# A change to a kernel

A Trainium2 kernel in raw Bass. Each change is traced through the code before it is run; then its result is given, and at the end why.

## The kernel

This version passes the check below. Parts that the changes do not touch are left out, as marked.

~~~python
import concourse.bass as bass
from concourse import mybir
from contextlib import ExitStack
F32 = mybir.dt.float32
F32R = mybir.dt.float32r
ACT = mybir.ActivationFunctionType
ALU = mybir.AluOpType
AX = mybir.AxisListType
B, T, C = 2, 2048, 256
H, D = 16, 64
HID = 1024
P = 128
TT = T // P
KC = C // P
QB = 512
NQB = T // QB
TQ = QB // P
NEG = -1.0e30
EPS_RMS, EPS_U, EPS_LN = 1e-5, 1e-6, 1e-5
CQ, CK, CG, CV = 0, D, 2 * D, 2 * D + 1
WCOLS = 3 * D + 2
ONE = WCOLS - 1
R_BIAS, R_SHIFT = D, 96
UNITS = [(qb, kt) for qb in range(NQB) for kt in range(TQ * (qb + 1))]
MAXES = [(qt, kc) for qt in range(TT) for kc in range(qt // TQ + 1)]
NU, NM = len(UNITS), len(MAXES)
LAG = 2
LEAD = 5
PR = 4
NPJ = TT // 2
NTR = 2 * NQB + NQB
NYM = 3
NXT = TT // 2
PAIRS = H // 2
OUTS = NQB * NYM
SOFTPLUS_PARTS = 7
GATE_PARTS = SOFTPLUS_PARTS + 2
GATE = 23
IDENT_MADE = 2
GP_CONSTANTS = 20 + H + 2
BEFORE = 2 * NU
def group_end(qb):
    return sum(1 for qt, _ in MAXES if qt // TQ <= qb)
def segment_steps(main, turned, projected, more, odd, new_x):
    extra = []
    if turned:
# ... lines 47 to 49 left out
        for v, (qt, kc) in enumerate(MAXES):
            qb = qt // TQ
            at = max(0.10 + 0.84 * v / (NM - 1), 0.01 + 0.045 * (2 * qb + 1) + 0.02)
            extra.append((at, ("max", v)))
# ... lines 54 to 63 left out
    if more:
        extra += [(0.60, ("weights",))]
    if main and not odd:
        extra += [(0.12, ("output weights",))]
    extra.sort(key=lambda e: e[0])
    length = [min(TQ, TQ * (qb + 1) - kt) for qb, kt in UNITS]
    steps, done, outs = [], 0, []
    def tile(name, u):
        if u < NU if main else u >= NU:
            steps.append((name, u % NU, not main))
        elif main and turned:
            steps.append((name, u - NU, True))
    if not main:
        steps = [step for _, step in extra]
        if not turned:
            return steps
    for u in range(LEAD if main else NU, NU + LEAD):
        tile("scores", u)
        tile("values", u - LAG)
        qb, kt = UNITS[(u - LAG) % NU]
        if main and u - LAG < NU and kt == TQ * (qb + 1) - 1:
            steps.append(("divide", qb))
            if odd:
                outs += [(u + 1 + i, ("out", qb, i)) for i in range(NYM)]
        done += length[u % NU]
        while outs and outs[0][0] <= u:
            steps.append(outs.pop(0)[1])
        while main and extra and (extra[0][0] * sum(length) <= done or u == NU + LEAD - 1):
            steps.append(extra.pop(0)[1])
    assert not outs
    return steps
def attention(nc, x, wq, wk, wv, wproj, q_rms_w, k_rms_w, omega, u, sum_dram):
    ctx = ExitStack()
    with ctx:
        def sb(name, shape, dt=F32):
            return ctx.enter_context(nc.sbuf_tensor(name, shape, dt))
        def pb(name):
            return ctx.enter_context(nc.psum_tensor(name, [P, 512], F32))
        def sem(name):
            return ctx.enter_context(nc.semaphore(name))
        ident = sb("ident", [P, P])
        ident_r = sb("ident_r", [P, P], F32R)
        mask_kq = sb("mask_kq", [P, P], F32R)
        mask_qk = sb("mask_qk", [P, P], F32R)
# ... lines 108 to 122 left out
        k_ext = [sb(f"k_ext{i}", [P, T], F32R) for i in range(2)]
        q_ext = [sb(f"q_ext{i}", [P, T], F32R) for i in range(2)]
        q_max = [sb(f"q_max{i}", [P, T], F32R) for i in range(2)]
        bias = [sb(f"bias{i}", [P, TT, NQB]) for i in range(2)]
        away = sb("away", [P, TT, NQB])
        key_no = sb("key_no", [P, TT])
        exps = sb("exps", [P, PR, QB])
        y_tok = sb("y_tok", [P, TT, P])
        yt_hi = sb("yt_hi", [P, QB], F32R)
        yt_lo = sb("yt_lo", [P, QB], F32R)
        wp_in = sb("wp_in", [P, C])
        wp_hi = sb("wp_hi", [P, C], F32R)
        wp_lo = sb("wp_lo", [P, C], F32R)
        sumsq = sb("sumsq", [P, 2, TT])
        mean_sq = sb("mean_sq", [P, 2, TT])
        rs = sb("rs", [P, 2, TT])
        power = sb("power", [P, 2 * TT])
        g = sb("g", [P, 10, TT])
        c_hi = sb("c_hi", [P, TT], F32R)
        jc_hi = sb("jc_hi", [P, TT], F32R)
        maxes = sb("maxes", [P, TT, NQB])
        neg_max = sb("neg_max", [P, TT], F32R)
        recip = sb("recip", [P, TQ])
        omega_eff = sb("omega_eff", [P, H])
        slopes = sb("slopes", [P, H])
        u_gate = sb("u_gate", [P, H, D])
        u_norm = sb("u_norm", [P, 2, H])
        half = sb("half", [P, H])
        one = sb("one", [P, KC])
        qk_w = sb("qk_w", [P, D])
        rms_in = sb("rms_in", [P, 2, D])
        ps_s = [pb(f"ps_s{i}") for i in range(2)]
        ps_m = [pb(f"ps_m{i}") for i in range(2)]
        ps_v = pb("ps_v")
        ps_p = pb("ps_p")
        ps_t = pb("ps_t")
        ps_y = pb("ps_y")
        s_par = sem("s_par")
        s_cg = sem("s_cg")
        s_cv = sem("s_cv")
        s_ce = sem("s_ce")
        s_pw = sem("s_pw")
        s_const = sem("s_const")
# ... lines 166 to 171 left out
        wg_done = sem("wg_done")
        w_done = sem("w_done")
        wp_load = sem("wp_load")
        wp_done = sem("wp_done")
        pj_full = sem("pj_full")
        pj_free = sem("pj_free")
        sq_done = sem("sq_done")
        ss_part = sem("ss_part")
        ms_done = sem("ms_done")
        rs_done = sem("rs_done")
        nrm = sem("nrm")
        gate = sem("gate")
        gate_e = sem("gate_e")
        tok_done = sem("tok_done")
        tr_full = sem("tr_full")
        tr_free = sem("tr_free")
        qk_hi = sem("qk_hi")
        dup = [[sem(f"dup{i}{qb}") for qb in range(NQB)] for i in range(2)]
        mx_full = sem("mx_full")
        mx_free = sem("mx_free")
        nm_done = sem("nm_done")
        st_full = sem("st_full")
        ex_done = sem("ex_done")
        pv_done = sem("pv_done")
        rc_done = sem("rc_done")
        y_done = sem("y_done")
        ym_full = sem("ym_full")
        ym_free = sem("ym_free")
        yt_done = sem("yt_done")
        sum_out = sem("sum_out")
        def first_bank(j):
            return (ps_y, ps_v)[j % 2]
        class Segment:
            def __init__(self, main, turned, projected, h_projected, w, h_w, slot, pair=-1, hp=0, ym=0, yt=0, ym_last=0, new_x=False, batch=0):
                self.main, self.turned, self.projected, self.h_projected = main, turned, projected, h_projected
                self.w, self.h_w, self.slot, self.other = w, h_w, slot, 1 - slot
                self.pair, self.hp, self.ym, self.yt, self.ym_last, self.new_x = pair, hp, ym, yt, ym_last, new_x
                self.batch = batch
                self.steps = segment_steps(main is not None, turned is not None, projected is not None,
                                           w is not None, slot == 1, new_x)
            def attended(self, ahead):
                return (self.turned, self.other, self.pair + self.slot) if ahead else (self.main, self.slot, self.pair)
        def over_heads(eng, begin, segment, end):
            begin()
            segment(Segment(None, None, 0, 0, 1, 1, 1))
            segment(Segment(None, 0, 1, 1, 2, 2, 1))
            def pair_of(first, hp, batch):
                g = 2 * (first + hp)
                ym = NXT * (batch + 1) + OUTS * (first + hp)
                yt = NXT * (batch + 1) + NQB * (first + hp)
                h = 2 * hp
                segment(Segment(g, g + 1, g + 2, h + 2, g + 3, h + 3, 0, first + hp, hp, ym, yt, ym, batch=batch))
                return g, h, ym, yt
            for batch in range(B):
# ... lines 226 to 231 left out
                more = batch + 1 < B
                segment(Segment(g + 1, g + 2, g + 3, h + 3, g + 4 if more else None, 0, 1, first + hp, hp, ym, yt, ym, batch=batch))
                hp = PAIRS - 1
                g, ym, yt = g + 2, ym + OUTS, yt + NQB
                if more:
                    segment(Segment(g, g + 1, g + 2, 0, g + 3, 1, 0, first + hp, hp, ym + NXT, yt + NXT, ym, new_x=True, batch=batch))
                    segment(Segment(g + 1, g + 2, g + 3, 1, g + 4, 2, 1, first + hp, hp, ym + NXT, yt + NXT, ym, batch=batch))
                else:
                    segment(Segment(g, g + 1, None, 0, None, 0, 0, first + hp, hp, ym, yt, ym, batch=batch))
                    segment(Segment(g + 1, None, None, 0, None, 0, 1, first + hp, hp, ym, yt, ym, batch=batch))
                end(batch)
        block = ctx.enter_context(nc.Block())
        @block.sync
        def _(sp):
# ... lines 246 to 248 left out
            def load_weights(n, h):
                sp.wait_ge(w_done, 1 + 2 * n)
                for dst, src in ((CQ, wq), (CK, wk), (CV, wv)):
                    sp.dma_start(w_in[:, :, dst:dst + D],
                                 src[:, bass.ds(h * D, D)].rearrange("(k p) d -> p k d", p=P)).then_inc(w_load, 16)
            def load_x_rows(batch, ym, j):
                if j >= 2:
                    sp.wait_ge(ym_full, 1 + ym + j - 1)
                row = batch * T + 2 * j * P
                sp.dma_start(x_rows[j % 2][:], x[row:row + 2 * P, :].rearrange("(t p) c -> p t c", p=P)).then_inc(xr_in[j % 2], 16)
            def load_acc(batch):
                sp.dma_start(acc[:], x[batch * T:(batch + 1) * T, :].rearrange("(t p) c -> p t c", p=P)).then_inc(x_in, 16)
            def begin():
                load_weights(0, 0)
                for j in range(NXT):
                    load_x_rows(0, 0, j)
                load_acc(0)
            def segment(sg):
                if sg.main is not None and sg.slot == 0:
                    sp.wait_ge(wp_done, 1 + 2 * sg.pair)
                    sp.dma_start(wp_in[:], wproj[bass.ds(sg.hp * P, P), :]).then_inc(wp_load, 16)
                if sg.new_x:
                    for j in range(NXT):
                        load_x_rows(1, sg.ym - NXT, j)
                for qc in range(NQB):
                    if sg.turned is not None:
                        n, s = sg.turned, sg.other
                        cols = slice(qc * QB, (qc + 1) * QB)
                        sp.wait_ge(qk_hi, 1 + 2 * NQB * n + 2 * qc + 1)
                        sp.dma_start(k_split[s][0:D, cols].bitcast(F32), k_ext[s][0:D, cols].bitcast(F32)).then_inc(dup[s][qc], 16)
                        sp.wait_ge(qk_hi, 1 + 2 * NQB * n + 2 * qc + 2)
                        sp.dma_start(q_twice[s][0:D, cols].bitcast(F32), q_max[s][0:D, cols].bitcast(F32)).then_inc(dup[s][qc], 16)
                        sp.dma_start(q_twice[s][D:P, cols].bitcast(F32), q_max[s][0:D, cols].bitcast(F32)).then_inc(dup[s][qc], 16)
                if sg.w is not None:
                    load_weights(sg.w, sg.h_w)
            def end(batch):
                for qb in range(NQB):
                    sp.wait_ge(ym_free, 1 + NXT * B + OUTS * PAIRS * (batch + 1) - NYM * (NQB - 1 - qb))
                    sp.dma_start(sum_dram[batch * T + qb * QB:batch * T + (qb + 1) * QB, :].rearrange("(t p) c -> p t c", p=P),
                                 acc[:, qb * TQ:(qb + 1) * TQ, :]).then_inc(sum_out, 16)
                sp.wait_ge(sum_out, 16 * NQB * (batch + 1))
                if batch + 1 < B:
                    load_acc(batch + 1)
            over_heads(sp, begin, segment, end)
        @block.gpsimd
        def _(gp):
            made = [0]
            def link(ins):
                made[0] += 1
                ins.then_inc(s_cg, 1)
                gp.wait_ge(s_cg, made[0])
            gp.sem_inc(w_done, 1)
            gp.sem_inc(wp_done, 1)
            link(nc.gpsimd.memset(ident[:], 0.0))
            link(nc.gpsimd.affine_select(out=ident[:], in_=ident[:], compare_op=ALU.not_equal, fill=1.0, base=0,
                                        pattern=[[-1, P]], channel_multiplier=1))
            assert made[0] == IDENT_MADE
# ... lines 306 to 320 left out
            link(nc.gpsimd.affine_select(out=mask_f[:, 1, :], in_=mask_f[:, 1, :], compare_op=ALU.is_ge, fill=NEG,
                                        base=0, pattern=[[-1, P]], channel_multiplier=1))
            link(nc.gpsimd.memset(k_tok[:, :, R_SHIFT:R_SHIFT + 1], 1.0))
            for r in range(2):
                link(nc.gpsimd.iota(q_tok[:, :, R_BIAS + r:R_BIAS + r + 1], pattern=[[-P, TT], [0, 1]], base=0,
                                   channel_multiplier=-1, allow_small_or_imprecise_dtypes=True))
            link(nc.gpsimd.memset(q_tok[:, :, R_BIAS + 2:R_BIAS + 4], 1.0))
            link(nc.gpsimd.iota(key_no[:], pattern=[[P, TT]], base=0, channel_multiplier=1,
                               allow_small_or_imprecise_dtypes=True))
            link(nc.gpsimd.iota(away[:], pattern=[[P, TT], [-QB, NQB]], base=0, channel_multiplier=1,
                               allow_small_or_imprecise_dtypes=True))
            ytok_rows = y_tok[:].rearrange("p t c -> p (t c)")
            link(nc.gpsimd.iota(ytok_rows[D:D + 2, :], pattern=[[0, NQB], [-1, QB]], base=0, channel_multiplier=0,
                               allow_small_or_imprecise_dtypes=True))
            assert made[0] == GP_CONSTANTS
            gp.wait_ge(s_cv, 2)
            nc.gpsimd.tensor_tensor(u_norm[:, 1, :], u_norm[:, 0, :], half[:], ALU.pow).then_inc(s_pw, 1)
            def split_weights(n):
                gp.wait_ge(w_load, 48 * (n + 1))
                gp.wait_ge(wg_done, n + 2)
                gp.wait_ge(pj_full, 1 + NPJ * n)
                nc.gpsimd.tensor_tensor(w_hi[:], w_in[:], one[:].unsqueeze(2).broadcast_to([P, KC, WCOLS]), ALU.mult).then_inc(w_done, 1)
                gp.wait_ge(w_done, 1 + 2 * n + 1)
                nc.gpsimd.tensor_tensor(w_lo[:], w_in[:], w_hi[:].bitcast(F32), ALU.subtract).then_inc(w_done, 1)
            def begin():
                split_weights(0)
            def segment(sg):
                for step in sg.steps:
                    if step[0] == "weights":
                        split_weights(sg.w)
                    if step[0] == "values in":
                        n = sg.turned
                        gp.wait_ge(pj_free, 1 + NPJ * (n + 1))
                        gp.wait_ge(pv_done, BEFORE + NU * (n - 1))
                        nc.gpsimd.tensor_tensor(values[sg.other][:, :, 0:D], raw[:, :, CV:CV + D],
                                                one[:, 0:1].unsqueeze(2).broadcast_to([P, TT, D]), ALU.mult).then_inc(v_in, 1)
                    if step[0] == "square":
                        n = sg.projected
                        gp.wait_ge(pj_free, 1 + NPJ * (n + 1))
                        if sg.turned is not None:
                            gp.wait_ge(tr_free, 1 + NTR * sg.turned + 2 * NQB)
                        nc.gpsimd.tensor_tensor(k_tok[:, :, 0:D], raw[:, :, CK:CK + D], raw[:, :, CK:CK + D], ALU.mult)
                        nc.gpsimd.tensor_tensor(q_tok[:, :, 0:D], raw[:, :, CQ:CQ + D], raw[:, :, CQ:CQ + D], ALU.mult).then_inc(sq_done, 1)
# ... lines 364 to 369 left out
                    if step[0] == "output weights":
                        gp.wait_ge(wp_load, 16 * (sg.pair + 1))
                        gp.wait_ge(ym_full, 1 + sg.ym_last)
                        nc.gpsimd.tensor_tensor(wp_hi[:], wp_in[:], one[:, 0:1].broadcast_to([P, C]), ALU.mult).then_inc(wp_done, 1)
                        gp.wait_ge(wp_done, 1 + 2 * sg.pair + 1)
                        nc.gpsimd.tensor_tensor(wp_lo[:], wp_in[:], wp_hi[:].bitcast(F32), ALU.subtract).then_inc(wp_done, 1)
            over_heads(gp, begin, segment, lambda batch: None)
        @block.scalar
        def _(act):
# ... lines 379 to 383 left out
            def turn_x(j, ym, bank=ps_y):
                act.wait_ge(ym_full, 1 + ym + j + 1)
                nc.scalar.activation(xt_hi[:, :, j * 2 * P:(j + 1) * 2 * P],
                                     bank[:].rearrange("p (k t) -> p k t", k=KC), ACT.Copy).then_inc(yt_done, 1)
            def begin():
                for j in range(NXT):
                    turn_x(j, 0, first_bank(j))
                act.wait_ge(s_cv, 4)
                nc.scalar.activation(g[:, 1, :], g[:, 0, :], ACT.Exp).then_inc(s_ce, 1)
            def segment(sg):
                for step in sg.steps:
                    if step[0] == "scores":
                        u_ = step[1]
                        n, slot, _ = sg.attended(step[2])
                        qb, kt = UNITS[u_]
                        off = max(0, kt - TQ * qb) * P
                        act.wait_ge(st_full, NU * n + u_ + 1)
                        act.wait_ge(pv_done, BEFORE + NU * n + u_ + 1 - PR)
                        nc.scalar.activation(exps[:, u_ % PR, off:QB], ps_s[u_ % 2][:, off:QB], ACT.Exp,
                                             bias=bias[slot][:, kt, qb:qb + 1]).then_inc(ex_done, 1)
                    if step[0] == "new x":
# ... lines 405 to 417 left out
                    if step[0] == "turn":
                        m, i = sg.turned, step[1]
                        cols = slice((i // 2) * QB, (i // 2 + 1) * QB)
                        dst = (k_ext, q_max)[i % 2][sg.other]
                        act.wait_ge(tr_full, 1 + NTR * m + i + 1)
                        nc.scalar.activation(dst[:, cols], ps_t[:], ACT.Copy).then_inc(qk_hi, 1)
                    if step[0] == "out" and step[2] == 0:
                        qb = step[1]
                        act.wait_ge(ym_full, 1 + sg.ym + NYM * qb + 1)
                        nc.scalar.activation(yt_hi[:], ps_y[:], ACT.Copy).then_inc(yt_done, 1)
            over_heads(act, begin, segment, lambda batch: None)
        @block.vector
        def _(dve):
            def softplus(link, x_ap, out_ap, part):
                e, s, z, p, r = (g[:, i, :] for i in (1, 2, 3, 4, 5))
                if part == 0:
                    link(nc.vector.tensor_scalar(s, e, 2.0, None, ALU.add))
                    link(nc.vector.reciprocal(r, s))
                if part == 1:
                    link(nc.vector.tensor_tensor(s, e, r, ALU.mult))
                    link(nc.vector.tensor_tensor(z, s, s, ALU.mult))
                if part == 2:
                    link(nc.vector.tensor_scalar(p, z, 1.0 / 15, None, ALU.mult))
                for k in {2: (13,), 3: (11, 9), 4: (7, 5), 5: (3,)}.get(part, ()):
                    link(nc.vector.scalar_tensor_tensor(p, p, 1.0 / k, z, ALU.add, ALU.mult))
                if part == 5:
                    link(nc.vector.scalar_tensor_tensor(p, p, 1.0, s, ALU.add, ALU.mult))
                if part == 6:
                    link(nc.vector.tensor_scalar(r, x_ap, 0.0, None, ALU.max))
                    link(nc.vector.scalar_tensor_tensor(out_ap, p, 2.0, r, ALU.mult, ALU.add))
            def turn_x(j, yt, bank=ps_y):
                dve.wait_ge(yt_done, yt + j + 1)
                cols = slice(j * 2 * P, (j + 1) * 2 * P)
                nc.vector.tensor_tensor(xt_lo[:, :, cols], bank[:].rearrange("p (k t) -> p k t", k=KC),
                                        xt_hi[:, :, cols].bitcast(F32), ALU.subtract).then_inc(ym_free, 1)
# ... lines 453 to 456 left out
            def link(ins):
                count[0] += 1
                ins.then_inc(s_cv, 1)
                dve.wait_ge(s_cv, count[0])
# ... lines 461 to 463 left out
            link(nc.vector.tensor_reduce(u_norm[:, 0, :], exps[:, 0:2, :].rearrange("p a (h d) -> p (a h) d", d=D), AX.X, ALU.add))
            link(nc.vector.tensor_scalar(g[:, 6, :], omega_eff[:], 0.0, None, ALU.add))
            link(nc.vector.scalar_tensor_tensor(g[:, 0, :], g[:, 6, :], -1.0, g[:, 6, :], ALU.mult, ALU.min))
            dve.wait_ge(s_ce, 1)
# ... lines 468 to 470 left out
            dve.wait_ge(s_pw, 1)
            link(nc.vector.tensor_scalar(u_norm[:, 0, :], u_norm[:, 1, :], EPS_U, None, ALU.max))
            link(nc.vector.reciprocal(u_norm[:, 1, :], u_norm[:, 0, :]))
            link(nc.vector.tensor_tensor(u_gate[:], u_gate[:], u_norm[:, 1, :].unsqueeze(2).broadcast_to([P, H, D]), ALU.mult))
            link(nc.vector.tensor_scalar(rms_in[:, 1, :], rms_in[:, 1, :], D ** -0.5, None, ALU.mult))
            link(nc.vector.tensor_tensor(u_gate[:], u_gate[:], rms_in[:, 1:2, :].broadcast_to([P, H, D]), ALU.mult))
            link(nc.vector.tensor_tensor(qk_w[:], rms_in[:, 0, :], rms_in[:, 1, :], ALU.mult))
            nc.vector.tensor_copy(ident_r[:], ident[:])
            nc.vector.tensor_copy(mask_kq[:], mask_f[:, 0, :])
            nc.vector.tensor_copy(mask_qk[:], mask_f[:, 1, :])
            rows = y_tok[:].rearrange("p t c -> p (t c)")
            for i in range(2):
                link(nc.vector.tensor_copy(q_ext[i][D:P, :], q_tok[D:P, :, R_BIAS + 4:R_BIAS + 5].broadcast_to([D, TT, P])))
                link(nc.vector.tensor_copy(q_ext[i][D:D + 2, :], rows[D:D + 2, :]))
            nc.vector.memset(mean_sq[:], 1.0).then_inc(s_const, 1)
            dve.sem_inc(wg_done, 1)
            dve.sem_inc(ms_done, 1)
            dve.sem_inc(gate, 1)
            dve.sem_inc(tr_free, 1)
            dve.sem_inc(mx_free, 2)
            dve.sem_inc(nm_done, 1)
            dve.sem_inc(y_done, 1)
            dve.sem_inc(nrm, 1)
            dve.wait_ge(s_const, 1)
            def gate_weights(n, h):
                dve.wait_ge(w_load, 48 * (n + 1))
                dve.wait_ge(wg_done, n + 1)
                nc.vector.tensor_tensor(wg_tmp[:], w_in[:, :, CK:CK + D],
                                        u_gate[:, bass.ds(h, 1), :].broadcast_to([P, KC, D]), ALU.mult).then_inc(wg_t, 1)
                dve.wait_ge(wg_t, n + 1)
                nc.vector.tensor_reduce(w_in[:, :, CG:CG + 1], wg_tmp[:], AX.X, ALU.add).then_inc(wg_done, 1)
            def begin():
                gate_weights(0, 0)
            def segment(sg):
                n, second = sg.main, sg.slot
                m, s = sg.turned, sg.other
                gcount = [0]
                def glink(ins):
                    gcount[0] += 1
                    ins.then_inc(gate, 1)
                    dve.wait_ge(gate, 1 + GATE * sg.projected + gcount[0])
                for step in sg.steps:
                    if step[0] == "weights":
# ... lines 514 to 516 left out
                    if step[0] == "bias":
                        dve.wait_ge(gate, 1 + GATE * (m + 1))
                        dve.wait_ge(ex_done, BEFORE + NU * (m - 1))
                        nc.vector.tensor_tensor(bias[s][:], away[:], k_tok[:, :, R_BIAS:R_BIAS + 1].broadcast_to([P, TT, NQB]),
                                                ALU.mult).then_inc(bias_done, 1)
                    if step[0] == "sumsq":
# ... lines 523 to 531 left out
                    if step == ("gate a", 1):
                        glink(nc.vector.tensor_tensor(q_tok[:, :, 0:D], raw[:, :, CQ:CQ + D],
                                                      rs[:, 1, :].unsqueeze(2).broadcast_to([P, TT, D]), ALU.mult))
                    if step == ("gate b", 0):
                        glink(nc.vector.tensor_tensor(k_tok[:, :, 0:D], raw[:, :, CK:CK + D],
                                                      rs[:, 0, :].unsqueeze(2).broadcast_to([P, TT, D]), ALU.mult))
                    if step == ("gate b", 1):
                        glink(nc.vector.tensor_tensor(q_tok[:, :, 0:D], q_tok[:, :, 0:D],
                                                      qk_w[:].unsqueeze(1).broadcast_to([P, TT, D]), ALU.mult))
                    c, jc = k_tok[:, :, R_BIAS], k_tok[:, :, R_BIAS + 2]
                    if step[0] == "gate c" and step[1] < SOFTPLUS_PARTS:
# ... lines 543 to 545 left out
                    if step == ("gate c", SOFTPLUS_PARTS):
                        glink(nc.vector.tensor_scalar(c, g[:, 7, :], omega_eff[:, bass.ds(sg.h_projected, 1)], None, ALU.mult))
                        glink(nc.vector.tensor_tensor(jc, c, key_no[:], ALU.mult))
                    if step == ("gate c", SOFTPLUS_PARTS + 1):
# ... lines 550 to 554 left out
                    if step[0] == "turn":
                        i = step[1]
                        cols = slice((i // 2) * QB, (i // 2 + 1) * QB)
                        dve.wait_ge(qk_hi, 1 + 2 * NQB * m + i + 1)
                        dst, hi = ((k_split[s][D:P, cols], k_ext[s]), (q_ext[s][0:D, cols], q_max[s]))[i % 2]
                        nc.vector.tensor_tensor(dst, ps_t[0:D, :], hi[0:D, cols].bitcast(F32), ALU.subtract).then_inc(tr_free, 1)
                    if step[0] == "max":
                        v = step[1]
                        qt, kc = MAXES[v]
                        width = min(QB, (qt + 1) * P - kc * QB)
                        dve.wait_ge(mx_full, NM * m + v + 1)
                        if v == 0:
                            dve.wait_ge(nm_done, 1 + NQB * m)
                        nc.vector.tensor_reduce(maxes[:, qt, kc:kc + 1], ps_m[v % 2][:, 0:width], AX.X, ALU.max).then_inc(mx_free, 1)
                    if step[0] == "negmax":
                        qb = step[1]
                        dve.wait_ge(mx_free, 2 + NM * m + group_end(qb))
                        nc.vector.tensor_reduce(neg_max[:, qb * TQ:(qb + 1) * TQ], maxes[:, qb * TQ:(qb + 1) * TQ, 0:qb + 1],
                                                AX.X, ALU.max, negate=True).then_inc(nm_done, 1)
                    if step[0] == "shift":
                        qb = step[1]
                        dve.wait_ge(tr_full, 1 + NTR * m + 2 * NQB + qb + 1)
                        nc.vector.tensor_copy(q_ext[s][R_SHIFT:R_SHIFT + 1, qb * QB:(qb + 1) * QB],
                                              ps_t[R_SHIFT:R_SHIFT + 1, :]).then_inc(tr_free, 1)
                    if step[0] == "divide":
                        qb = step[1]
                        pv = ps_v[:, 0:TQ * (D + 1)].rearrange("p (t c) -> p t c", t=TQ)
                        dve.wait_ge(pv_done, BEFORE + NU * n + len([1 for q, _ in UNITS if q <= qb]))
                        dve.wait_ge(y_done, 1 + NQB * n + qb)
                        nc.vector.reciprocal(recip[:], pv[:, :, D]).then_inc(rc_done, 1)
                        dve.wait_ge(rc_done, NQB * n + qb + 1)
                        nc.vector.tensor_tensor(y_tok[:, qb * TQ:(qb + 1) * TQ, second * D:(second + 1) * D],
                                                pv[:, :, 0:D], recip[:].unsqueeze(2).broadcast_to([P, TQ, D]), ALU.mult).then_inc(y_done, 1)
                    if step[0] == "out":
                        qb, i = step[1], step[2]
                        if i == 0:
                            dve.wait_ge(yt_done, sg.yt + qb + 1)
                            nc.vector.tensor_tensor(yt_lo[:], ps_y[:], yt_hi[:].bitcast(F32), ALU.subtract).then_inc(ym_free, 1)
                        else:
                            t0 = qb * TQ + 2 * (i - 1)
                            if qb == 0 and i == 1:
                                dve.wait_ge(x_in, 16 * (sg.batch + 1))
                            dve.wait_ge(ym_full, 1 + sg.ym + NYM * qb + i + 1)
                            nc.vector.tensor_tensor(acc[:, t0:t0 + 2, :], acc[:, t0:t0 + 2, :],
                                                    ps_y[:].rearrange("p (t c) -> p t c", t=2), ALU.add).then_inc(ym_free, 1)
            over_heads(dve, begin, segment, lambda batch: None)
        @block.tensor
        def _(pe):
            pe.wait_ge(s_cg, IDENT_MADE)
            pe.sem_inc(pj_full, 1)
            pe.sem_inc(tr_full, 1)
            pe.sem_inc(ym_full, 1)
            pe.sem_inc(pv_done, BEFORE)
            def turn_x(j, ym, batch):
                pe.wait_ge(xr_in[j % 2], 16 * (NXT // 2 * batch + j // 2 + 1))
                pe.wait_ge(ym_free, 1 + ym + (max(0, j - 1) if batch == 0 else j))
                bank = first_bank(j) if batch == 0 else ps_y
                for k in range(KC):
                    for t in range(2):
                        last = nc.tensor.transpose(bank[:, (2 * k + t) * P:(2 * k + t + 1) * P],
                                                   x_rows[j % 2][:, t, k * P:(k + 1) * P], ident[:])
                last.then_inc(ym_full, 1)
            def begin():
                for j in range(NXT):
                    turn_x(j, 0, 0)
                pe.wait_ge(s_const, 1)
            def split_product(out, pairs):
                terms = [(a, c) for (ah, al), (ch, cl) in pairs for a, c in ((ah, ch), (ah, cl), (al, ch))]
                for i, (a, c) in enumerate(terms):
                    last = nc.tensor.matmul(out, a, c, start=i == 0, stop=i == len(terms) - 1)
                return last
            def segment(sg):
                m, s = sg.turned, sg.other
                for step in sg.steps:
                    if step[0] == "new x":
                        turn_x(step[1], sg.ym - NXT, 1)
                    if step[0] == "scores":
                        u_ = step[1]
                        n, second, pair = sg.attended(step[2])
                        qb, kt = UNITS[u_]
                        diag = kt >= TQ * qb
                        off = max(0, kt - TQ * qb) * P
                        if kt == 0:
                            pe.wait_ge(tr_free, 1 + NTR * n + 2 * NQB + qb + 1)
                            pe.wait_ge(dup[second][qb], 48 * (pair + 1))
                        if u_ == 0:
                            pe.wait_ge(v_in, 1 + n + 1)
                            pe.wait_ge(bias_done, n + 1)
                        pe.wait_ge(ex_done, BEFORE + NU * n + u_ + 1 - 2)
                        out = ps_s[u_ % 2][:, off:QB]
                        q = slice(qb * QB + off, (qb + 1) * QB)
                        k = slice(kt * P, (kt + 1) * P)
                        nc.tensor.matmul(out, k_split[second][:, k], q_twice[second][:, q], start=True, stop=False)
                        last = nc.tensor.matmul(out, k_ext[second][:, k], q_ext[second][:, q], start=False, stop=not diag)
                        if diag:
                            last = nc.tensor.matmul(ps_s[u_ % 2][:, off:off + P], ident_r[:], mask_kq[:], start=False, stop=True)
                        last.then_inc(st_full, 1)
                    if step[0] == "values":
                        u_ = step[1]
                        n, second, _ = sg.attended(step[2])
                        qb, kt = UNITS[u_]
                        pe.wait_ge(ex_done, BEFORE + NU * n + u_ + 1)
                        if kt == 0:
                            pe.wait_ge(y_done, 1 + NQB * n + qb)
                        for t in range(max(0, kt - TQ * qb), TQ):
                            last = nc.tensor.matmul(ps_v[:, t * (D + 1):(t + 1) * (D + 1)],
                                                    exps[:, u_ % PR, t * P:(t + 1) * P],
                                                    values[second][:, kt, :],
                                                    start=(kt == 0 and t == 0), stop=(kt == TQ * qb + t),
                                                    skip_group_check=True)
                        last.then_inc(pv_done, 1)
                    if step[0] == "project":
# ... lines 667 to 679 left out
                    if step[0] == "turn":
                        i = step[1]
                        if i == 0:
                            pe.wait_ge(gate, 1 + GATE * (m + 1))
                        pe.wait_ge(tr_free, 1 + NTR * m + i)
                        src = (k_tok, q_tok)[i % 2]
                        for t in range(TQ):
                            last = nc.tensor.transpose(ps_t[:, t * P:(t + 1) * P], src[:, (i // 2) * TQ + t, :], ident[:])
                        last.then_inc(tr_full, 1)
                    if step[0] == "max":
                        v = step[1]
                        qt, kc = MAXES[v]
                        if kc == 0 and qt % TQ == 0:
                            pe.wait_ge(qk_hi, 1 + 2 * NQB * m + 2 * (qt // TQ) + 2)
                        pe.wait_ge(mx_free, 2 + NM * m + v + 1 - 2)
                        width = min(QB, (qt + 1) * P - kc * QB)
                        diag = kc == qt // TQ
                        last = nc.tensor.matmul(ps_m[v % 2][:, 0:width], q_max[s][:, qt * P:(qt + 1) * P],
                                                k_ext[s][:, kc * QB:kc * QB + width], start=True, stop=not diag)
                        if diag:
                            last = nc.tensor.matmul(ps_m[v % 2][:, width - P:width], ident_r[:], mask_qk[:], start=False, stop=True)
                        last.then_inc(mx_full, 1)
                    if step[0] == "shift":
                        qb = step[1]
                        pe.wait_ge(nm_done, 1 + NQB * m + qb + 1)
                        pe.wait_ge(tr_free, 1 + NTR * m + 2 * NQB + qb)
                        for t in range(TQ):
                            col = neg_max[:, qb * TQ + t:qb * TQ + t + 1]
                            last = nc.tensor.matmul(ps_t[:, t * P:(t + 1) * P], col.broadcast_to([P, P]), ident_r[:],
                                                    start=True, stop=True)
                        last.then_inc(tr_full, 1)
                    if step[0] == "out":
                        qb, i = step[1], step[2]
                        pe.wait_ge(ym_free, 1 + sg.ym + NYM * qb + i)
                        if i == 0:
                            pe.wait_ge(y_done, 1 + NQB * sg.main + qb + 1)
                            for t in range(TQ):
                                last = nc.tensor.transpose(ps_y[:, t * P:(t + 1) * P], y_tok[:, qb * TQ + t, :], ident[:])
                        else:
                            if qb == 0:
                                pe.wait_ge(wp_done, 1 + 2 * (sg.pair + 1))
                            for t in range(2):
                                tok = slice((2 * (i - 1) + t) * P, (2 * (i - 1) + t + 1) * P)
                                last = split_product(ps_y[:, t * C:(t + 1) * C], [((yt_hi[:, tok], yt_lo[:, tok]), (wp_hi[:], wp_lo[:]))])
                        last.then_inc(ym_full, 1)
            over_heads(pe, begin, segment, lambda batch: None)
NTOK = 512
NBLK = B * T // NTOK
OC = HID // P
NT = NTOK // P
STAGES = 4
AR = 4
def split_sum(nc, out, pairs):
    terms = [(a, c) for (ah, al), (ch, cl) in pairs for a, c in ((ah, ch), (ah, cl), (al, ch))]
    for i, (a, c) in enumerate(terms):
        last = nc.tensor.matmul(out, a, c, start=i == 0, stop=i == len(terms) - 1)
    return last
def stage_target(item, half, table):
    hi, lo, row, narrow = table[item]
    if narrow:
        cut = slice((row + 2 * half) * P, (row + 2 * half + 2) * P)
        return [w[:, :, cut].rearrange("p k (o c) -> p o k c", o=2) for w in (hi, lo)]
    return [w[:, 4 * half:4 * half + 4, row * P:(row + 1) * P] for w in (hi, lo)]
def ffn_up(nc, sum_dram, x1_dram, w1_w, w1_s, w2_w, w2_s, h1_w, h1_s, a_dram):
    ctx = ExitStack()
    with ctx:
        def sb(name, shape, dt=F32):
            return ctx.enter_context(nc.sbuf_tensor(name, shape, dt))
        def pb(name):
            return ctx.enter_context(nc.psum_tensor(name, [P, 512], F32))
        def sem(name):
            return ctx.enter_context(nc.semaphore(name))
        ident = sb("up_ident", [P, P])
        stage = [sb(f"up_stage{i}", [P, 8 * P]) for i in range(STAGES)]
        w1_hi, w1_lo = sb("w1_hi", [P, KC, HID], F32R), sb("w1_lo", [P, KC, HID], F32R)
# ... lines 755 to 766 left out
        gelu = sb("gelu", [P, AR, NTOK])
        ps_t = [pb(f"up_t{i}") for i in range(2)]
        ps_1 = [pb(f"up_1{i}") for i in range(2)]
        ps_2 = [pb(f"up_2{i}") for i in range(2)]
# ... lines 771 to 793 left out
        stored = [sem(f"up_stored{i}") for i in range(AR)]
        table = [(w1_hi, w1_lo, 4 * i, True) for i in range(2)] + [(w2_hi, w2_lo, 4 * i, True) for i in range(2)] \
            + [(h1_hi, h1_lo, i, False) for i in range(OC)]
        rows = [(w, slice(4 * i * P, 4 * (i + 1) * P)) for w in (w1_w, w2_w) for i in range(2)] \
            + [(h1_w, slice(i * P, (i + 1) * P)) for i in range(OC)]
        NW = 2 * len(table)
        FIRST = 8
        assert NW == FIRST + 2 * OC
        def over_blocks(eng, first_x, body):
            first_x(0)
            body(0, True, True)
            with eng.Fori(1, NBLK - 1) as i:
                body(i, True, False)
            body(NBLK - 1, False, False)
        block = ctx.enter_context(nc.Block())
        def load_x(sp, i):
            rows = sum_dram[bass.ds(i * NTOK, NTOK), :].rearrange("(t p) c -> p t c", p=P)
            if not isinstance(i, int) or i > 0:
                sp.wait_ge(x1_out, 16 * i)
            sp.dma_start(x_tok[:], rows).then_inc(x_load, 16)
        def store_x1(sp, i):
            rows = x1_dram[bass.ds(i * NTOK, NTOK), :].rearrange("(t p) c -> p t c", p=P)
            sp.wait_ge(xt_full, 2 * (i + 1))
            sp.dma_start(rows, x_tok[:]).then_inc(x1_out, 16)
        def sp_body(i, more, first):
            sp = nc.sync
            if more:
                load_x(sp, i + 1)
            for o in range(OC):
                if more and o == 3:
                    store_x1(sp, i + 1)
                sp.wait_ge(gelu_done, 2 + OC * i + o + 1)
                sp.dma_start(a_dram[o * P:(o + 1) * P, bass.ds(i * NTOK, NTOK)], gelu[:, o % AR, :]).then_inc(stored[o % AR], 16)
        @block.sync
        def _(sp):
            load_x(sp, 0)
            for i, s in enumerate((w1_s, w2_s, h1_s)):
                sp.dma_start(scale[:, i, :], s.rearrange("(o p) -> p o", p=P), allow_slow_non_contiguous=True).then_inc(par, 16)
            for i, (w, cut) in enumerate(rows):
                if i >= STAGES:
# ... lines 834 to 841 left out
        def _(gp):
            nc.gpsimd.memset(ident[:], 0.0).then_inc(made, 1)
            gp.wait_ge(made, 1)
            nc.gpsimd.affine_select(out=ident[:], in_=ident[:], compare_op=ALU.not_equal, fill=1.0, base=0,
# ... lines 846 to 848 left out
            def root(i):
                gp.wait_ge(var_done, i + 1)
                nc.gpsimd.tensor_tensor(rs[:, 1, :], rs[:, 0, :], power[:], ALU.pow).then_inc(rs_done, 1)
            def body(i, more, first):
                if more:
                    root(i + 1)
            over_blocks(gp, root, body)
        @block.scalar
        def _(act):
# ... lines 858 to 860 left out
            def weights(r):
                act.wait_ge(wt_full, r + 1)
                out = stage_target(r // 2, r % 2, table)[0]
                src = ps_t[r % 2][:].rearrange("p (o k c) -> p o k c", o=2, k=2) if table[r // 2][3] \
                    else ps_t[r % 2][:].rearrange("p (k c) -> p k c", k=4)
                nc.scalar.activation(out, src, ACT.Copy).then_inc(wt_hi, 1)
            for r in range(FIRST):
                weights(r)
            def turn_x(i):
                for e in range(2):
                    act.wait_ge(xt_full, 2 * i + e + 1)
                    nc.scalar.activation(x_hi[:, :, 2 * e * P:2 * (e + 1) * P],
                                         ps_t[e][:].rearrange("p (k t) -> p k t", k=KC), ACT.Copy).then_inc(xt_hi, 1)
            def body(i, more, first):
                for o in range(OC):
# ... lines 876 to 894 left out
        def _(dve):
# ... lines 896 to 898 left out
            def weights(r):
                dve.wait_ge(wt_hi, r + 1)
                hi, lo = stage_target(r // 2, r % 2, table)
                src = ps_t[r % 2][:].rearrange("p (o k c) -> p o k c", o=2, k=2) if table[r // 2][3] \
                    else ps_t[r % 2][:].rearrange("p (k c) -> p k c", k=4)
                nc.vector.tensor_tensor(lo, src, hi.bitcast(F32), ALU.subtract).then_inc(wt_free, 1)
            def normalise_x(i):
# ... lines 906 to 914 left out
                dve.wait_ge(bn_done, 2 * i + 2)
                nc.vector.tensor_scalar(rs[:, 0, :], mean_var[:, :, 1], EPS_LN, None, ALU.add).then_inc(var_done, 1)
                dve.wait_ge(rs_done, i + 1)
                for t in range(NT):
# ... lines 919 to 925 left out
            def turn_x(i):
                for e in range(2):
                    dve.wait_ge(xt_hi, 2 * i + e + 1)
                    cut = slice(2 * e * P, 2 * (e + 1) * P)
                    nc.vector.tensor_tensor(x_lo[:, :, cut], ps_t[e][:].rearrange("p (k t) -> p k t", k=KC),
                                            x_hi[:, :, cut].bitcast(F32), ALU.subtract).then_inc(xt_free, 1)
# ... lines 932 to 949 left out
            def weights(r):
                pe.wait_ge(staged[(r // 2) % STAGES], 16 * (r // 2 // STAGES + 1))
                if r >= 2:
                    pe.wait_ge(wt_free, r - 1)
                for q in range(4):
                    last = nc.tensor.transpose(ps_t[r % 2][:, q * P:(q + 1) * P],
                                               stage[(r // 2) % STAGES][:, (4 * (r % 2) + q) * P:(4 * (r % 2) + q + 1) * P], ident[:])
                last.then_inc(wt_full, 1)
# ... lines 958 to 960 left out
            def turn_x(i):
                pe.wait_ge(ln_done, i + 1)
                for e in range(2):
                    pe.wait_ge(xt_free, 2 * i + e + 1)
                    for k in range(KC):
                        for t in range(2):
                            last = nc.tensor.transpose(ps_t[e][:, (2 * k + t) * P:(2 * k + t + 1) * P],
                                                       x_tok[:, 2 * e + t, k * P:(k + 1) * P], ident[:])
                    last.then_inc(xt_full, 1)
# ... lines 970 to 996 left out
def ffn_down(nc, a_dram, x1_dram, h2_w, h2_s, w3_w, w3_s, out):
    ctx = ExitStack()
    with ctx:
        def sb(name, shape, dt=F32):
            return ctx.enter_context(nc.sbuf_tensor(name, shape, dt))
        def pb(name):
            return ctx.enter_context(nc.psum_tensor(name, [P, 512], F32))
        def sem(name):
            return ctx.enter_context(nc.semaphore(name))
        ident = sb("dn_ident", [P, P])
# ... lines 1007 to 1021 left out
        ps_t = [pb(f"dn_t{i}") for i in range(2)]
# ... lines 1023 to 1048 left out
        NW = 2 * len(table)
        def over_blocks(eng, split_a, body):
            split_a(0)
            body(0, True, True)
            with eng.Fori(1, NBLK - 1) as i:
                body(i, True, False)
            body(NBLK - 1, False, False)
        def weights_at(o):
            return range(2 * (o + 1), NW if o == OC - 1 else 2 * (o + 2))
        block = ctx.enter_context(nc.Block())
        def load_a(sp, i):
            sp.dma_start(a_in[:], a_dram[:, bass.ds(i * NTOK, NTOK)].rearrange("(k p) n -> p k n", p=P)).then_inc(a_load, 16)
        def sp_body(i, more, first):
            sp = nc.sync
            sp.wait_ge(sum_done, 1 + NT * i)
            sp.dma_start(x_tok[:], x1_dram[bass.ds(i * NTOK, NTOK), :].rearrange("(t p) c -> p t c", p=P)).then_inc(x_load, 16)
            if more:
                sp.wait_ge(alo_done, 1 + OC * (i + 1))
                load_a(sp, i + 1)
            sp.wait_ge(ln_done, i + 1)
            sp.dma_start(out[bass.ds(i * NTOK, NTOK), :].rearrange("(t p) c -> p t c", p=P), y[:]).then_inc(out_done, 16)
        @block.sync
        def _(sp):
            sp.dma_start(scale[:], h2_s.rearrange("(o p) -> p o", p=P), allow_slow_non_contiguous=True).then_inc(par, 16)
            sp.dma_start(scale_out[:], w3_s.partition_broadcast(P)).then_inc(par, 16)
            for i, (w, cut) in enumerate(rows):
                if i >= 2:
                    sp.wait_ge(wt_full, 2 * (i - 1))
                sp.dma_start(stage[i % 2][:], w[cut, :]).then_inc(staged[i % 2], 16)
                if i == 1:
                    load_a(sp, 0)
            over_blocks(sp, lambda i: None, sp_body)
            sp.wait_ge(out_done, 1 + 16 * NBLK)
        @block.gpsimd
        def _(gp):
            nc.gpsimd.memset(power[:], -0.5)
            nc.gpsimd.memset(ident[:], 0.0).then_inc(made, 1)
            gp.wait_ge(made, 1)
            nc.gpsimd.affine_select(out=ident[:], in_=ident[:], compare_op=ALU.not_equal, fill=1.0, base=0,
                                    pattern=[[-1, P]], channel_multiplier=1).then_inc(made, 1)
            def body(i, more, first):
                gp.wait_ge(var_done, i + 1)
                nc.gpsimd.tensor_tensor(rs[:, 1, :], rs[:, 0, :], power[:], ALU.pow).then_inc(rs_done, 1)
            over_blocks(gp, lambda i: None, body)
# ... lines 1093 to 1096 left out
            def weights(r):
                act.wait_ge(wt_full, r + 1)
                nc.scalar.activation(stage_target(r // 2, r % 2, table)[0], ps_t[r % 2][:].rearrange("p (k c) -> p k c", k=4),
                                     ACT.Copy).then_inc(wt_hi, 1)
# ... lines 1101 to 1103 left out
            def split_a(i):
                act.wait_ge(a_load, 16 * (i + 1))
                for k in range(OC):
                    if k == 0:
                        act.wait_ge(l3_full, 1 + OC * i)
                    nc.scalar.activation(a_hi[:, k, :], a_in[:, k, :], ACT.Copy).then_inc(ahi_done, 1)
# ... lines 1110 to 1124 left out
        def _(dve):
# ... lines 1126 to 1130 left out
            def weights(r):
                dve.wait_ge(wt_hi, r + 1)
                hi, lo = stage_target(r // 2, r % 2, table)
                nc.vector.tensor_tensor(lo, ps_t[r % 2][:].rearrange("p (k c) -> p k c", k=4), hi.bitcast(F32),
                                        ALU.subtract).then_inc(wt_free, 1)
# ... lines 1136 to 1138 left out
            def split_a(i, tiles=range(OC)):
                for k in tiles:
                    dve.wait_ge(ahi_done, OC * i + k + 1)
                    nc.vector.tensor_tensor(a_lo[:, k, :], a_in[:, k, :], a_hi[:, k, :].bitcast(F32), ALU.subtract).then_inc(alo_done, 1)
            def body(i, more, first):
# ... lines 1144 to 1168 left out
                dve.wait_ge(bn_done, 2 * i + 2)
                nc.vector.tensor_scalar(rs[:, 0, :], mean_var[:, :, 1], EPS_LN, None, ALU.add).then_inc(var_done, 1)
                dve.wait_ge(rs_done, i + 1)
                for t in range(NT):
# ... lines 1173 to 1181 left out
            def weights(r):
                pe.wait_ge(staged[(r // 2) % 2], 16 * (r // 4 + 1))
                if r >= 2:
                    pe.wait_ge(wt_free, r - 1)
                for q in range(4):
                    last = nc.tensor.transpose(ps_t[r % 2][:, q * P:(q + 1) * P],
                                               stage[(r // 2) % 2][:, (4 * (r % 2) + q) * P:(4 * (r % 2) + q + 1) * P], ident[:])
                last.then_inc(wt_full, 1)
# ... lines 1190 to 1219 left out
def program(nc, a, out):
    attended = nc.dram_tensor("attended", (B * T, C), F32, kind="Internal").ap()
    x1 = nc.dram_tensor("x1", (B * T, C), F32, kind="Internal").ap()
    hidden = nc.dram_tensor("hidden", (HID, B * T), F32, kind="Internal").ap()
    attention(nc, a["L0_attn_x"], a["L0_attn_Wq"], a["L0_attn_Wk"], a["L0_attn_Wv"], a["L0_attn_Wproj"],
              a["L0_attn_q_rms_w"], a["L0_attn_k_rms_w"], a["L0_attn_omega"], a["L0_attn_u"], attended)
    ffn_up(nc, attended, x1, a["L0_ffn_w1_w"], a["L0_ffn_w1_s"], a["L0_ffn_w2_w"], a["L0_ffn_w2_s"], a["L0_ffn_h1_w"],
           a["L0_ffn_h1_s"], hidden)
    ffn_down(nc, hidden, x1, a["L0_ffn_h2_w"], a["L0_ffn_h2_s"], a["L0_ffn_w3_w"], a["L0_ffn_w3_s"], out)
SHAPES = {"L0_attn_x": (B * T, C), "L0_attn_Wq": (C, H * D), "L0_attn_Wk": (C, H * D), "L0_attn_Wv": (C, H * D),
# ... lines 1230 to 1233 left out
def kernel(**inputs):
# ... lines 1235 to 1240 left out
    for name, shape in SHAPES.items():
        a = _np.ascontiguousarray(inputs[name]).reshape(shape)
        arrays[f"in_{name}_dram"] = a
        aps[name] = nc.dram_tensor(f"in_{name}_dram", a.shape, _mybir.dt.from_np(a.dtype), kind="ExternalInput").ap()
    out = nc.dram_tensor("out_0_dram", (B * T, C), _mybir.dt.float32, kind="ExternalOutput").ap()
# ... lines 1246 to 1249 left out
~~~

## The check

Each version is built for the chip and then run in the instruction-level simulator with its race detector on. The run must end, and the outputs must be finite and agree with the reference within bounds. A version can fail by a data race, a semaphore race, a deadlock, NaN or inf, wrong values, a read of memory that it has not written, or a refusal by the build. The simulator fills memory that was never written with NaN and refuses most reads of bytes that still belong to an earlier tile.

## Change 1, to the kernel above

~~~diff
--- before.py
+++ after.py
@@ -141,7 +141,8 @@
         c_hi = sb("c_hi", [P, TT], F32R)
         jc_hi = sb("jc_hi", [P, TT], F32R)
         maxes = sb("maxes", [P, TT, NQB])
-        neg_max = sb("neg_max", [P, TT], F32R)
+        neg_max = sb("neg_max", [P, TT])
+        shift_rows = sb("shift_rows", [TQ, 2, P], F32R)
         recip = sb("recip", [P, TQ])
         omega_eff = sb("omega_eff", [P, H])
         slopes = sb("slopes", [P, H])
@@ -190,6 +191,8 @@
         mx_full = sem("mx_full")
         mx_free = sem("mx_free")
         nm_done = sem("nm_done")
+        row_made = sem("row_made")
+        row_in = sem("row_in")
         st_full = sem("st_full")
         ex_done = sem("ex_done")
         pv_done = sem("pv_done")
@@ -281,6 +284,11 @@
                         sp.dma_start(q_twice[s][D:P, cols].bitcast(F32), q_max[s][0:D, cols].bitcast(F32)).then_inc(dup[s][qc], 16)
                 if sg.w is not None:
                     load_weights(sg.w, sg.h_w)
+                if sg.turned is not None:
+                    for qb in range(NQB):
+                        sp.wait_ge(row_made, NQB * sg.turned + qb + 1)
+                        sp.dma_start(q_ext[sg.other][R_SHIFT:R_SHIFT + 1, qb * QB:(qb + 1) * QB].bitcast(F32).rearrange("o (t p) -> o t p", t=TQ),
+                                     shift_rows[:, qb % 2, :].bitcast(F32)).then_inc(row_in, 16)
             def end(batch):
                 for qb in range(NQB):
                     sp.wait_ge(ym_free, 1 + NXT * B + OUTS * PAIRS * (batch + 1) - NYM * (NQB - 1 - qb))
@@ -489,6 +497,7 @@
             dve.sem_inc(tr_free, 1)
             dve.sem_inc(mx_free, 2)
             dve.sem_inc(nm_done, 1)
+            dve.sem_inc(row_in, 16)
             dve.sem_inc(y_done, 1)
             dve.sem_inc(nrm, 1)
             dve.wait_ge(s_const, 1)
@@ -574,8 +583,10 @@
                     if step[0] == "shift":
                         qb = step[1]
                         dve.wait_ge(tr_full, 1 + NTR * m + 2 * NQB + qb + 1)
-                        nc.vector.tensor_copy(q_ext[s][R_SHIFT:R_SHIFT + 1, qb * QB:(qb + 1) * QB],
-                                              ps_t[R_SHIFT:R_SHIFT + 1, :]).then_inc(tr_free, 1)
+                        dve.wait_ge(row_in, 16 + 16 * (NQB * m + qb - 1))
+                        nc.vector.tensor_copy(shift_rows[:, qb % 2, :], ps_t[0:TQ, 0:P]).then_inc(row_made, 1)
+                        dve.wait_ge(row_made, NQB * m + qb + 1)
+                        dve.sem_inc(tr_free, 1)
                     if step[0] == "divide":
                         qb = step[1]
                         pv = ps_v[:, 0:TQ * (D + 1)].rearrange("p (t c) -> p t c", t=TQ)
@@ -635,7 +646,7 @@
                         diag = kt >= TQ * qb
                         off = max(0, kt - TQ * qb) * P
                         if kt == 0:
-                            pe.wait_ge(tr_free, 1 + NTR * n + 2 * NQB + qb + 1)
+                            pe.wait_ge(row_in, 16 + 16 * (NQB * n + qb + 1))
                             pe.wait_ge(dup[second][qb], 48 * (pair + 1))
                         if u_ == 0:
                             pe.wait_ge(v_in, 1 + n + 1)
@@ -703,11 +714,7 @@
                         qb = step[1]
                         pe.wait_ge(nm_done, 1 + NQB * m + qb + 1)
                         pe.wait_ge(tr_free, 1 + NTR * m + 2 * NQB + qb)
-                        for t in range(TQ):
-                            col = neg_max[:, qb * TQ + t:qb * TQ + t + 1]
-                            last = nc.tensor.matmul(ps_t[:, t * P:(t + 1) * P], col.broadcast_to([P, P]), ident_r[:],
-                                                    start=True, stop=True)
-                        last.then_inc(tr_full, 1)
+                        nc.tensor.transpose(ps_t[0:TQ, 0:P], neg_max[:, qb * TQ:(qb + 1) * TQ], ident[:]).then_inc(tr_full, 1)
                     if step[0] == "out":
                         qb, i = step[1], step[2]
                         pe.wait_ge(ym_free, 1 + sg.ym + NYM * qb + i)
~~~

### Trace

1. The diff, hunk by hunk.
 - SBUF: `neg_max` becomes plain F32. `shift_rows` [4, 2, 128] F32R is added, two slots of 512 bytes per partition.
 - Semaphores `row_made` and `row_in` are added.
 - SP: at the end of each segment with `turned`, four DMAs copy `shift_rows[:, qb % 2, :]` to row 96 of `q_ext[sg.other]`. Each waits on `row_made` and adds 16 to `row_in`.
 - DVE setup: `dve.sem_inc(row_in, 16)`.
 - DVE "shift": waits on `tr_full` and `row_in`, copies `ps_t[0:TQ, 0:P]` to a slot, increments `row_made`, waits for it, then increments `tr_free`.
 - PE "scores": the `tr_free` wait at `kt == 0` becomes a `row_in` wait.
 - PE "shift": four broadcast matmuls become one transpose of `neg_max` into `ps_t[0:4, 0:128]`.

2. Is the transpose legal and correct? The input is [128, 4] F32, the identity [128, 128] F32, and the output [4, 128] F32 in one bank, so the dtypes agree. `ident` is complete, since PE waits `s_cg >= IDENT_MADE` first. Output row t, column p equals `neg_max[p, qb*4+t]`. The destination view "o (t p) -> o t p" puts that at column t*128+p, which is where the old code placed token p of tile t. The copy into F32R does the rounding that `neg_max` used to carry. The values agree.

3. Is every byte written before it is read? `neg_max` is written by "negmax", and PE still waits `nm_done >= 1 + NQB*m + qb + 1`. PE writes all of `ps_t[0:4, 0:128]`, and `tr_full` on the transpose covers DVE's read. The slot is written in full before `row_made`. No unwritten byte is read.

4. Is `ps_t` released correctly? DVE waits `row_made >= NQB*m+qb+1`, which is the completion of its own copy, and only then runs `sem_inc(tr_free, 1)`. The Trainium skill says that a sequencer-only increment is not a completion signal by itself, but the wait in front supplies the completion. `tr_free` still gains one per shift, so NTR = 12 per head holds.

5. Can the row DMA overwrite `q_ext` row 96 while PE still reads it for the earlier head of that slot? SP waits on `row_made`, which follows `tr_full` from PE's transpose. That transpose is issued after the scores matmuls of the earlier segment, and matmuls complete in program order. The setup write of rows D:P comes earlier on DVE, behind linked waits. This hazard closes.

6. Shapes and space. The destination view is [1, 4, 128] and the source [4, 128]. The counts agree at 512. Whether the builder accepts the leading 1 is not shown by printed lines. The added space is 1 KiB per partition; part of the SBUF list is left out, so no total can be formed.

7. Can SP hang? Row DMAs come after `load_weights` and, with `new_x`, after eight `load_x_rows`. DVE's shift qb=2 needs DMA 0 of this segment, hence SP must already have passed those waits. `load_weights(n)` waits `w_done >= 1+2n`, so the split of set n-1, done in an earlier segment. `load_x_rows` j=7 needs six "new x" transposes on PE. Positions of "new x" and "shift" are in left-out lines of `segment_steps`. Shift qb=2 follows max entry 23 of 40, at about 0.10 + 0.84*23/39 = 0.60. The projection in the same segment needs the new x, which suggests that it comes earlier, but the printed lines do not settle this.

8. How many row DMAs can be in flight on `row_in`? Number them N = NQB*m + qb. DVE before writing for N waits 16 + 16*(N-1), meant as "DMAs 0..N-2 have landed". For N=0 the bound is 0 and for N=1 it is 16, so both pass on the setup increment. DVE then makes rows 0 and 1, and SP issues DMA 0 on `row_made >= 1` and DMA 1 on `row_made >= 2`. SP has no wait on `row_in`, so nothing orders DMA 1 after DMA 0.

9. What can satisfy the wait at N=2? It is `wait_ge(row_in, 32)`, meant as DMA 0 complete, so that slot 0 may be overwritten. DMA 0 and DMA 1 both increment `row_in`. The Trainium skill states that participating engines finish independently, and that two DMAs in flight sharing one semaphore can let an early wait pass on the later one's increments. Here the slowest non-1 dimension is 4 on both sides, so k = 4 on the SP queue, and the sequencer writes the remaining 12 at once. With both issued and nothing landed the value can be 16 + 12 + 12 = 40, already above 32. DVE may then overwrite slot 0 while DMA 0 still reads it.

10. Middle and last trips. At N=6 the wait is 96; DMAs 4 and 5 may be in flight together, and the same substitution applies. The last head behaves alike for its qb = 2 and 3. PE's wait `16 + 16*(NQB*n + qb + 1)` asks for DMA N, while DMA N+1 on the same semaphore may be in flight, so the row-96 read for qb=0 can also be released early. Only the wait for qb=3 of a head, before the next head's DMAs, asks for the full total of what has been issued.

11. Does the existing code share a DMA semaphore this way? `dup` has one semaphore per slot and qb, and its wait asks for the full 48 of that group. `xr_in` has one per buffer. `sum_out` is awaited at its total. `row_in` breaks that arrangement, with intermediate counts awaited while a later DMA may be counting.

12. Weighing. Values, the `ps_t` release, and row-96 reuse all close. The possible hang and the shape question rest on unseen matters. The fault that stands is `row_in`: waits at an intermediate count that increments of two unordered DMAs can meet. It first arises at shift qb=2 of head 0. The overwritten slot is a data-race consequence of that wait being ambiguous, so the semaphore race should be reported first. The forecast is a semaphore race.

Verdict before the run: it fails with a semaphore race (chance of passing: 14 in 100).

### Result

The version failed with a semaphore race.

~~~text
SemaphoreRace: DVE (I-4230) waits for semaphore $142 row_in >= 32, which can be met by SP (I-104) (incremented it to 32) and also by SP (I-106) (incremented it to 48): on hardware the wait may pass after either.
~~~

## Trying a fix

Steps 8 and 9 found this: DVE's `row_in >= 32` means DMA 0 (I-104, reaching 32), yet I-106, DMA 1, can supply it. SP must wait for every earlier row DMA before issuing the next; one wait there also orders the PE waits of step 10.

~~~diff
--- before.py
+++ after.py
@@ -288,4 +288,5 @@
                     for qb in range(NQB):
                         sp.wait_ge(row_made, NQB * sg.turned + qb + 1)
+                        sp.wait_ge(row_in, 16 + 16 * (NQB * sg.turned + qb))
                         sp.dma_start(q_ext[sg.other][R_SHIFT:R_SHIFT + 1, qb * QB:(qb + 1) * QB].bitcast(F32).rearrange("o (t p) -> o t p", t=TQ),
                                      shift_rows[:, qb % 2, :].bitcast(F32)).then_inc(row_in, 16)
~~~

Before DMA N, SP now waits for 16 from the setup and 16 for each of DMAs 0 to N-1. Every later increment follows all those counted by the DVE and PE waits, so each count has one meaning. The added wait needs only DMAs already issued, so it closes no cycle by itself. What remains is SP's late place in the segment with `new_x`, whose step positions are left out, and a race hidden behind the first. Chance of passing: 86 in 100.

The patched version passed the check.

The run confirms that one added SP wait ends the reported race, that the check finds no second fault behind it, and that the simulated program ends with the right values; the patched version was not run on a chip. This is a cure: both slots, the transpose and the row DMAs stay, and each count gets one meaning. It gives up the overlap of two row DMAs on different slots; a semaphore per slot would keep it.

## Why change 1 failed

The Trainium skill gives the rule: when two DMAs in flight share a semaphore, the later one's increments can fill the count meant for the earlier. With k = 4, each has 12 increments written at once, so 16 + 12 + 12 = 40 passes 32 before any data moves. A chip could therefore overwrite `shift_rows` under the DMA (not run). Before the change no DMA took part: DVE wrote row 96 itself, and PE waited on `tr_free`.

The trace in hindsight. The forecast was right, and steps 8 and 9 decided it. The 40, the 96 at N = 6, k = 4 and NTR = 12 recount correctly. The last sentence of step 10 is too strong: PE reaches the scores of qb = 3 of a head in the segment that also turns the next head, whose row DMAs could by then be in flight on `row_in`, so that wait was not safely exact either. Step 7 rested partly on left-out positions of "new x", and step 6 left the leading 1 of the view open. The patched version keeps the row DMAs at the same place in the segment, with the same view, so the build accepts the view and the simulated run does not hang. Step 10's early release of PE, which the message does not name, is closed as well: SP issues no row DMA until all earlier ones have landed.

To carry over. When a change puts several DMAs on one semaphore, whether or not they reuse slots, check whether the increments of a later DMA in flight can meet a wait that is meant for an earlier one; one semaphore per slot, awaited before the next DMA of that slot is issued, keeps the count exact, and so does one shared semaphore awaited at its full total before each new DMA.
